# A change to a kernel

A Trainium2 kernel in raw Bass. Each change is traced through the code before it is run; then its result is given, and at the end why.

## The inputs

From the reference program:

~~~python
kernel_name = 'mk_decoder_postln_d1_seqx_r8_016e7c'
~~~

The reference program's inputs, by name, type and shape:

~~~text
x: float32 [16, 128, 256]
ctx_2048: float32 [16, 128, 256]
L0_attn_Wq: float32 [2048, 256]
L0_attn_Wk: float32 [2048, 256]
L0_attn_Wv: float32 [2048, 256]
L0_attn_Wa: float32 [2048, 256]
L0_attn_ba: float32 [2048]
L0_attn_Wb: float32 [16, 256]
L0_attn_bb: float32 [16]
L0_attn_Wg: float32 [2048, 256]
L0_attn_Wo: float32 [256, 2048]
L0_attn_qc_w: float32 [2048, 1, 4]
L0_attn_qc_b: float32 [2048]
L0_attn_kc_w: float32 [2048, 1, 4]
L0_attn_kc_b: float32 [2048]
L0_attn_vc_w: float32 [2048, 1, 4]
L0_attn_vc_b: float32 [2048]
L0_attn_ln_g: float32 [128]
L0_attn_ln_b: float32 [128]
L0_xattn_ssm_kernel: float32 [16, 256]
L0_xattn_D: float32 [16]
L0_ffn_gate_weight: float32 [64, 256]
L0_ffn_Wg: float32 [64, 176, 256]
L0_ffn_Wu: float32 [64, 176, 256]
L0_ffn_Wd: float32 [64, 256, 176]
L0_ffn_Sg: float32 [352, 256]
L0_ffn_Su: float32 [352, 256]
L0_ffn_Sd: float32 [256, 352]
~~~

## The kernel

This version passes the check below. Parts that the changes do not touch are left out, as marked.

~~~python
from contextlib import ExitStack
import concourse.bass as bass
import numpy as np
from concourse import mybir
FP32 = mybir.dt.float32
BF16 = mybir.dt.bfloat16
INT32 = mybir.dt.int32
UINT32 = mybir.dt.uint32
ALU = mybir.AluOpType
ACT = mybir.ActivationFunctionType
AXIS_X = mybir.AxisListType.X
P = 128
B, T, D = 16, 128, 256
H, DH = 16, 128
# ... lines 15 to 18 left out
DMA = 16
C = 16
NCHUNK = T // C
# ... lines 22 to 32 left out
    def sem(self, name):
        self.sems.append(self.ctx.enter_context(self.nc.semaphore(name)))
        return self.sems[-1]
def clear(nc, sems):
    numbers = sorted(s.num for s in sems)
    assert numbers == list(range(numbers[0], numbers[-1] + 1))
# ... lines 39 to 42 left out
def projections(nc, xT, w_heads, waT, ba, wbT, bb_col, bb_row, a_dram, bv_dram, gram_dram, beta_dram):
    QB = 4
    NQ = B // QB
    KINDS = 3
    UNITS = NQ * KINDS
    K_SCALE, Q_SCALE = 1.0 / DH, float(DH) ** -0.5
    SET = 4
    SETS = H // SET
    with ExitStack() as ctx:
# ... lines 52 to 71 left out
        gram = [m.sb(f"p1_gram{i}", [P, QB, NCHUNK, 2, C]) for i in range(2)]
        bv = [m.sb(f"p1_bv{i}", [P, QB, P]) for i in range(2)]
# ... lines 74 to 81 left out
        made = m.sem("p1_made")
# ... lines 83 to 98 left out
        gram_out, bv_out, a_out = ([m.sem(f"p1_{n}_out{i}") for i in range(2)] for n in ("gram", "bv", "a"))
# ... lines 100 to 107 left out
        def _(sp):
# ... lines 109 to 115 left out
            sp.dma_start(beta_dram.rearrange("b h t -> h b t"),
                         beta_h[:].rearrange("h (b t) -> h b t", b=B)).then_inc(beta_out, DMA)
            with sp.Fori(0, SETS) as hs:
                for j in range(SET):
                    h = hs * SET + j
                    for n in range(NQ):
# ... lines 122 to 125 left out
                        sp.dma_start(a_dram[j * NQ + n, bass.ds(hs * SET, SET), :, :].rearrange("h t i -> t h i"),
                                     dec[i][:]).then_inc(a_out[i], DMA)
                        sp.wait_ge(bv_cp, at)
                        sp.dma_start(bv_dram[b0:b0 + QB, bass.ds(h, 1), :, :].rearrange("b h t i -> t (b h) i"),
                                     bv[i][:]).then_inc(bv_out[i], DMA)
                        sp.wait_ge(gram_k_cp, at)
                        sp.wait_ge(gram_q_cp, at)
                        sp.dma_start(gram_dram[b0:b0 + QB, :, :, bass.ds(h, 1), :].rearrange("b c t h e -> t (b c) (h e)"),
                                     gram[i][:].rearrange("p b c s e -> p (b c) (s e)")).then_inc(gram_out[i], DMA)
# ... lines 135 to 142 left out
        def _(pool):
# ... lines 144 to 151 left out
            with pool.Fori(0, SETS) as hs:
                for j in range(SET):
                    for u in range(UNITS):
                        n, kind = divmod(u, KINDS)
                        at = hs * (SET * UNITS) + j * UNITS + u + 1
# ... lines 157 to 163 left out
                    pool.wait_ge(proj_done, hs * (SET * UNITS) + (j + 1) * UNITS)
                    pool.wait_ge(conv_done, hs * (SET * UNITS) + (j + 1) * UNITS)
# ... lines 166 to 170 left out
        def _(pe):
# ... lines 172 to 185 left out
            def project(hs, j, n):
                for kind in range(KINDS):
                    u = n * KINDS + kind
                    if not first_units(hs, j, u):
                        pe.wait_ge(conv_done, hs * (SET * UNITS) + j * UNITS + u - 3)
# ... lines 191 to 203 left out
            def grams(hs, j, n):
                at = hs * (SET * NQ) + j * NQ + n
                pe.wait_ge(silu_done, hs * (SET * UNITS) + j * UNITS + (n + 1) * KINDS)
# ... lines 207 to 215 left out
            def head(hs, j):
                for n in range(NQ):
                    if n + 1 < NQ:
                        project(hs, j, n + 1)
                    elif not last_head(hs, j):
# ... lines 221 to 234 left out
        def _(act):
# ... lines 236 to 241 left out
            def first_tap(hs, j, u):
                h = hs * 2 + j
                kind = u % KINDS
                at = hs * (SET * UNITS) + j * UNITS + u
# ... lines 246 to 251 left out
            def sigmoid(hs, j, u):
                at = hs * (SET * UNITS) + j * UNITS + u
# ... lines 254 to 256 left out
                else:
                    act.wait_ge(silu_done, hs * (SET * UNITS))
                nc.scalar.activation(sig[u % 2][:], y[u % 4][:], ACT.Sigmoid).then_inc(sig_done, 1)
            def copies(hs, j, n):
# ... lines 261 to 267 left out
                for half, scale, done in ((0, K_SCALE, gram_k_cp), (1, Q_SCALE, gram_q_cp)):
                    nc.scalar.activation(gram[i][:, :, :, half, :],
                                         ps_gram[:, :, half * T:(half + 1) * T].rearrange("p b (c s) -> p b c s", c=NCHUNK),
                                         ACT.Copy, scale=scale).then_inc(done, 1)
            def head(hs, j):
                for n in range(NQ):
                    for kind in range(KINDS):
# ... lines 275 to 277 left out
                        elif not last_head(hs, j):
# ... lines 279 to 288 left out
        def _(dve):
# ... lines 290 to 313 left out
            assert at == SPLIT, at
            dve.wait_ge(beta_sig, 2)
            def conv(hs, j, u):
                kind = u % KINDS
                at = hs * (SET * UNITS) + j * UNITS + u
                dve.wait_ge(y_init, at + 1)
                yv = y[u % 4][:].rearrange("p (b t) -> p b t", b=QB)
                pv = ps_proj[u % 4][:].rearrange("p (b t) -> p b t", b=QB)
                for s in range(1, TAPS):
                    if s > 1:
                        dve.wait_ge(tap, at * 2 + s - 1)
                    nc.vector.scalar_tensor_tensor(
                        out=yv[:, :, s:], in0=pv[:, :, 0:T - s],
                        scalar=par[j % 2][:, kind, TAPS - 1 - s:TAPS - s],
                        in1=yv[:, :, s:], op0=ALU.mult, op1=ALU.add).then_inc(
                            tap if s < TAPS - 1 else conv_done, 1)
            def head(hs, j):
                for n in range(NQ):
                    for kind in range(KINDS):
                        if n + 1 < NQ:
                            conv(hs, j, (n + 1) * KINDS + kind)
                        elif not last_head(hs, j):
                            conv(*next_head(hs, j), kind)
                    at = hs * (SET * NQ) + j * NQ + n
                    dve.wait_ge(gram_done, at + 1)
                    dve.wait_ge(bv_out[n % 2], hs * (SET * NQ // 2 * DMA) + (j * NQ + n) // 2 * DMA)
                    for b in range(QB):
                        last = nc.vector.tensor_scalar(
                            bv[n % 2][:, b, :], ps_v[:, b, :],
                            beta_t[:, n * QB + b, bass.ds(hs * SET + j, 1)], None, ALU.mult)
                    last.then_inc(bv_cp, 1)
            for kind in range(KINDS):
                conv(0, 0, kind)
            with dve.Fori(0, SETS - 1) as hs:
                for j in range(SET):
                    head(hs, j)
            for j in range(SET):
# ... lines 351 to 357 stand in the diff
    UB = H // HU
    UNITS = BG * UB
    NTURN = 3
    QUADS = HU // 4
    HALF = C // 2
    OLD = T - 2 * C
    ROUNDS = NCHUNK - 1
    PIECE = 2 * C
    LEAVES = GR * NCHUNK
    NZ = 2
    NS = 2
    ZB = BG // 2
    PAIRS = HALF * (HALF + 1) // 2
    DO = 4
    NDO = 2
# ... lines 373 to 380 stand in the diff
        zo = [m.sb(f"p2_zo{g}", [P, 2, C, DH]) for g in range(GR)]
        dec = [m.sb(f"p2_dec{half}", [P, HALF, DH]) for half in range(2)]
        gd = [m.sb(f"p2_gd{g}", [P, C, 2 * C]) for g in range(GR)]
        beta = [m.sb(f"p2_beta{g}", [P, C]) for g in range(GR)]
        w = [m.sb(f"p2_w{g}", [P, C + 1, DH]) for g in range(GR)]
        ws = [m.sb(f"p2_ws{i}", [P, HALF - 1, DH]) for i in range(NW)]
        pp = m.sb("p2_pp", [P, HALF, DH])
        turned = [m.sb(f"p2_turned{i}", [C + OLD, HU, DH]) for i in range(NTURN)]
        gcol = [m.sb(f"p2_gcol{i}", [C + OLD, HU, 2 * C]) for i in range(NTURN)]
        sums = [m.sb(f"p2_sums{i}", [P, UB * QUADS, DH]) for i in range(NS)]
        ident = m.sb("p2_ident", [P, P])
        diag_o = [m.sb(f"p2_diag_o{i}", [P, DO, P]) for i in range(NDO)]
        near_w = m.sb("p2_near_w", [P, BG, DH])
        near_g = m.sb("p2_near_g", [P, BG, 2, H, HALF])
        near_t = m.sb("p2_near_t", [DH, BG, H, HALF])
        ps_z = [m.ps(f"p2_ps_z{i}", [P, UB * QUADS, DH]) for i in range(NZ)]
        NN = 2
        ps_n = [m.ps(f"p2_ps_n{i}", [DH, BG // 2, H * HALF]) for i in range(NN)]
        ps_x = m.ps("p2_ps_x", [P, 2, 4, DH])
        ps_o = [m.ps(f"p2_ps_o{i}", [P, 4, DH]) for i in range(2)]
        zo_zero = m.sem("p2_zo_zero")
        cleared = m.sem("p2_cleared")
        lo_in = m.sem("p2_lo_in")
        hi_in = m.sem("p2_hi_in")
        bv_in = [m.sem(f"p2_bv_in{g}") for g in range(GR)]
        gd_in = [m.sem(f"p2_gd_in{g}") for g in range(GR)]
        step_done = m.sem("p2_step_done")
        half_done = m.sem("p2_half_done")
        leaf_done = m.sem("p2_leaf_done")
        near_in = [m.sem(f"p2_near_in{i}") for i in range(2)]
        near_g_in = m.sem("p2_near_g_in")
        near_mm = m.sem("p2_near_mm")
        near_cp = m.sem("p2_near_cp")
        x_done = m.sem("p2_x_done")
        x_read = m.sem("p2_x_read")
        diag_o_made = m.sem("p2_diag_o_made")
        pair_mm = m.sem("p2_pair_mm")
        o_bank = m.sem("p2_o_bank")
        o_cp = m.sem("p2_o_cp")
        o_out = [m.sem(f"p2_o_out{g}") for g in range(GR)]
        hist_done = [m.sem(f"p2_hist_done{g}") for g in range(GR)]
        kept = [m.sem(f"p2_kept{g}") for g in range(GR)]
        turned_in = [m.sem(f"p2_turned_in{i}") for i in range(NTURN)]
        mm_done = m.sem("p2_mm_done")
        u_saved = [m.sem(f"p2_u_saved{g}") for g in range(GR)]
# ... lines 426 to 432 stand in the diff
        def scale_ops(half, k):
            return 0 if k % 4 != 3 else 1 if half == 0 else 3 if k == 3 else 0
        MIDDLE = 2 + 1 + HALF + 1 + 2
        HALF_STEPS = [sum(step_ops(half, k) + scale_ops(half, k) for k in range(HALF)) for half in range(2)]
        STEPS = sum(HALF_STEPS) + MIDDLE + 1
        def rows_at(at, s):
            half, k = divmod(s, HALF)
            before = (HALF_STEPS[0] + MIDDLE) * half + sum(step_ops(half, x) + scale_ops(half, x) for x in range(k))
            return at * STEPS + before + step_ops(half, k)
        def scaled_at(at, bank):
            half, k = bank // 2, 3 if bank > 1 else bank * 4 + 3
            return rows_at(at, half * HALF + k) + scale_ops(half, k)
        def pairs_at(at, s):
            half, k = divmod(s, HALF)
            return (at * 2 + half) * PAIRS + k * (k + 1) // 2
        def state(g, s):
            half, k = divmod(s, HALF)
            return ws[k % NW] if k < HALF - 1 else w[g][:, 1 + half * HALF:1 + (half + 1) * HALF, :]
        def pieces(c):
            return [(r, min(PIECE, c * C - r)) for r in range(0, c * C, PIECE)]
        def carried(c):
            return sum(len(pieces(before)) for before in range(c))
        def loads(n):
            return sum(3 if x % UNITS < NTURN else 2 for x in range(n % NTURN, n + 1, NTURN))
        def seq_rows(dram, g, t0, n):
            return dram[g * BG:(g + 1) * BG, :, bass.ds(t0, n), :].rearrange("b h t i -> (b h) t i")
        @block.vector
        def _(dve):
            for g in range(GR):
                nc.vector.memset(zo[g][:], 0.0).then_inc(zo_zero, 1)
            def leaf(c, g):
                at = c * GR + g
                base = at * STEPS
                count = [0]
                def done(ins):
                    count[0] += 1
                    ins.then_inc(step_done, 1)
                    return count[0]
                def after(n):
                    if n:
                        dve.wait_ge(step_done, base + n)
                def mul(out, in0, in1):
                    return done(nc.vector.tensor_tensor(out=out, in0=in0, in1=in1, op=ALU.mult))
                def add(out, in0, in1):
                    return done(nc.vector.tensor_tensor(out=out, in0=in0, in1=in1, op=ALU.add))
                def add_scaled(acc, row, scalar):
                    return done(nc.vector.scalar_tensor_tensor(out=acc, in0=row, scalar=scalar, in1=acc,
                                                               op0=ALU.mult, op1=ALU.add))
                def gram(half, r, s):
                    return gd[g][:, half * HALF + r, s:s + 1]
                dve.wait_ge(lo_in, c * (GR * DMA) + (g + 1) * DMA)
                dve.wait_ge(bv_in[g], c * DMA + DMA)
# ... lines 485 to 491 stand in the diff
                    new = state(g, s)
                    z_at = 0
                    if k:
                        old, side = state(g, s - 1), zo[g][:, 0, s - 1, :]
                        after(p_at)
                        z_at = mul(z, z, pp[:, k - 1, :])
                    if half == 0:
                        if k == 0:
                            p_at = done(nc.vector.tensor_copy(pp[:, 0, :], dec[0][:, 0, :]))
                        else:
                            p_at = mul(pp[:, k, :], pp[:, k - 1, :], dec[0][:, k, :])
                    if k == 0 and at + half:
                        dve.wait_ge(pair_mm, pairs_at(at, s) - HALF)
                    elif 2 <= k < HALF - 1:
                        dve.wait_ge(pair_mm, pairs_at(at, s - 1))
                    if k:
                        after(max(w_at, u_at))
                        w_at = mul(new[:, 0:k, :], old[:, 0:k, :], dec[half][:, k:k + 1, :].broadcast_to([P, k, DH]))
                    side_at = 0
                    for r in range(k):
                        if k >= CHAINS and r % 2:
                            after(side_at)
                            if r == 1:
                                side_at = done(nc.vector.tensor_scalar(side, old[:, r, :], gram(half, r, s), None, ALU.mult))
                            else:
                                side_at = add_scaled(side, old[:, r, :], gram(half, r, s))
                        else:
                            after(z_at)
                            z_at = add_scaled(z, old[:, r, :], gram(half, r, s))
                    if k >= CHAINS:
# ... lines 522 to 524 left out
                    u_at = done(nc.vector.scalar_tensor_tensor(
                        out=new[:, k, :], in0=z, scalar=beta[g][:, s:s + 1], in1=w[g][:, 1 + s, :],
                        op0=ALU.mult, op1=ALU.subtract, reverse1=True))
                    assert base + u_at == rows_at(at, s), (u_at, rows_at(at, s) - base)
                    return p_at, w_at, u_at
                p_at = w_at = u_at = o_at = 0
                for k in range(HALF):
                    p_at, w_at, u_at = step(0, k, p_at, w_at, u_at)
                    if k % 4 == 3:
# ... lines 534 to 537 left out
                        rows = slice(k - 3, k + 1)
                        o_at = mul(zo[g][:, 1, rows, :], zo[g][:, 1, rows, :], pp[:, rows, :])
                        assert base + o_at == scaled_at(at, k // 4)
                after(o_at)
                for f in range(2):
                    h_at = mul(zo[g][:, f, HALF:, :], zo[g][:, f, HALF:, :], pp[:, HALF - 1:HALF, :].broadcast_to([P, HALF, DH]))
                w_at = done(nc.vector.tensor_copy(w[g][:, 0, :], pp[:, HALF - 1, :]))
                dve.wait_ge(hi_in, c * (GR * DMA) + (g + 1) * DMA)
# ... lines 546 to 551 left out
                d_at = mul(zo[g][:, 0, 0, :], pp[:, HALF - 1, :], w[g][:, 0, :])
                if 0 < c < ROUNDS:
                    after(d_at)
                    dve.wait_ge(kept[g], c * 2)
                    for r0, rows in pieces(c):
                        nc.vector.tensor_tensor(out=hist[g][:, r0:r0 + rows], in0=hist[g][:, r0:r0 + rows],
                                                in1=zo[g][:, 0, 0:1, :].broadcast_to([P, rows, DH]),
                                                op=ALU.mult).then_inc(hist_done[g], 1)
                after(h_at)
                for q in range(2):
                    dve.wait_ge(x_done, at * BANKS + q + 1)
                    rows = slice(HALF + q * 4, HALF + q * 4 + 4)
                    z_at = add(zo[g][:, 0, rows, :], zo[g][:, 0, rows, :], ps_x[:, q])
# ... lines 565 to 568 left out
                for k in range(HALF):
                    p_at, w_at, u_at = step(1, k, p_at, w_at, u_at)
                    if k == 3:
                        dve.wait_ge(x_done, at * BANKS + BANKS)
                        for q in range(2):
                            rows = slice(HALF + q * 4, HALF + q * 4 + 4)
                            o_at = add(zo[g][:, 1, rows, :], zo[g][:, 1, rows, :], ps_x[:, q])
                        after(o_at)
                        dve.sem_inc(x_read, 1)
                        o_at = mul(zo[g][:, 1, HALF:, :], zo[g][:, 1, HALF:, :], pp[:])
                        assert base + o_at == scaled_at(at, 2)
                after(max(d_at, u_at))
                mul(zo[g][:, 0, 1:1 + HALF, :], w[g][:, 1:1 + HALF, :], pp[:, HALF - 1:HALF, :].broadcast_to([P, HALF, DH]))
                assert count[0] == STEPS, (count[0], STEPS)
                after(count[0])
                if 0 < c < ROUNDS:
                    dve.wait_ge(hist_done[g], carried(c + 1))
                dve.sem_inc(leaf_done, 1)
            for c in range(NCHUNK):
                for g in range(GR):
                    leaf(c, g)
        @block.gpsimd
        def _(pool):
            def load_half(at, half):
                c, g = divmod(at, GR)
                pool.dma_start(dec[half][:], seq_rows(a_dram, g, c * C + half * HALF, HALF)).then_inc((lo_in, hi_in)[half], DMA)
            def load_gram(c, g):
                pool.dma_start(w[g][:, 1:, :], seq_rows(bv_dram, g, c * C, C)).then_inc(bv_in[g], DMA)
                for b in range(BG):
                    pool.dma_start(gd[g][b * H:(b + 1) * H], gram_dram[g * BG + b, c, c * C:(c + 1) * C]
                                   .rearrange("t h e -> h t e")).then_inc(gd_in[g], DMA)
                pool.dma_start(beta[g][:], beta_dram[g * BG:(g + 1) * BG, :, bass.ds(c * C, C)]
                               .rearrange("b h t -> (b h) t")).then_inc(gd_in[g], DMA)
            def store_o(at):
                g = at % GR
                pool.wait_ge(o_cp, (at + 1) * BANKS)
                pool.dma_start(seq_rows(o_dram, g, at // GR * C, C)[:, :, 0:DH], zo[g][:, 1]).then_inc(o_out[g], DMA)
            def send_rows(at):
                g = at % GR
# ... lines 608 to 610 left out
                for b in range(BG):
                    pool.dma_start(near_w[:, b, :], w[g][b * H:(b + 1) * H, 1:1 + HALF, :]).then_inc(near_in[b // ZB], DMA)
            def load_near(at):
                c, g = divmod(at, GR)
                if at:
                    pool.wait_ge(near_mm, at * BANKS)
                for h in range(H):
                    for f in range(2):
                        e0 = f * C + HALF
                        pool.dma_start(near_g[h * HALF:(h + 1) * HALF, :, f, h, :],
                                       gram_dram[g * BG:(g + 1) * BG, c, c * C:c * C + HALF, h, e0:e0 + HALF]
                                       .rearrange("b r e -> r b e")).then_inc(near_g_in, DMA)
            load_half(0, 0)
            load_gram(0, 0)
            load_half(0, 1)
            load_gram(0, 1)
            for i in range(NTURN):
                nc.gpsimd.memset(turned[i][:], 0.0).then_inc(cleared, 1)
                nc.gpsimd.memset(gcol[i][:], 0.0).then_inc(cleared, 1)
            nc.gpsimd.memset(near_g[:], 0.0).then_inc(cleared, 1)
            nc.gpsimd.memset(ident[:], 0.0).then_inc(cleared, 1)
            pool.wait_ge(cleared, 2 * NTURN + 2)
            nc.gpsimd.affine_select(out=ident[:], in_=ident[:], compare_op=ALU.not_equal, fill=1.0, base=0,
                                    pattern=[[-1, P]], channel_multiplier=1).then_inc(cleared, 1)
            pool.wait_ge(cleared, 2 * NTURN + 3)
            load_near(0)
            for at in range(LEAVES):
                c, g = divmod(at, GR)
                if at:
                    store_o(at - 1)
                send_rows(at)
                if at + 1 < LEAVES:
                    load_half(at + 1, 0)
                    load_near(at + 1)
                    pool.wait_ge(leaf_done, at + 1)
                    load_half(at + 1, 1)
                if c < ROUNDS:
                    pool.wait_ge(u_saved[g], (c + 1) * 2 * DMA)
                    if c + 1 < ROUNDS:
                        pool.wait_ge(kept[g], (c + 1) * 2)
                    pool.wait_ge(pair_mm, (at + 1) * 2 * PAIRS)
                    for i in range(2):
                        pool.wait_ge(near_in[i], (at + 1) * ZB * DMA)
                    load_gram(c + 1, g)
# ... lines 655 to 662 stand in the diff
                return hist_dram[g, r0:r0 + n].rearrange("r p i -> p r i")
            sp.wait_ge(cleared, 2 * NTURN + 3)
            for at in range(ROUNDS * GR):
                c, g = divmod(at, GR)
                rows = (c + 1) * C
                known = c * C if c else HALF
                def load_columns(u):
                    n = at * UNITS + u
                    b, h0 = u // UB, u % UB * HU
                    if n >= NTURN:
                        sp.wait_ge(mm_done, n - NTURN + 1)
                    sp.dma_start(gcol[n % NTURN][0:rows], gram_dram[g * BG + b, c + 1, 0:rows, h0:h0 + HU]).then_inc(
                        turned_in[n % NTURN], DMA)
                def load_rows(u, r0, r1):
                    n = at * UNITS + u
                    sp.dma_start(turned[n % NTURN][r0:r1], hist_dram[g, r0:r1, u * HU:(u + 1) * HU]).then_inc(
                        turned_in[n % NTURN], DMA)
                for j, (r0, n) in enumerate(pieces(c)):
                    sp.wait_ge(hist_done[g], carried(c) + j + 1)
                    sp.dma_start(by_seq(g, r0, n), hist[g][:, r0:r0 + n]).then_inc(hist_saved[g], DMA)
                for u in range(NTURN):
                    load_columns(u)
                    if c:
                        sp.wait_ge(hist_saved[g], carried(c + 1) * DMA)
                        load_rows(u, 0, known)
                sp.wait_ge(leaf_done, at + 1)
                sp.dma_start(by_seq(g, c * C, HALF), zo[g][:, 0, 1:1 + HALF, :]).then_inc(u_saved[g], DMA)
                sp.dma_start(by_seq(g, c * C + HALF, HALF), w[g][:, 1 + HALF:, :]).then_inc(u_saved[g], DMA)
                sp.wait_ge(u_saved[g], (c + 1) * 2 * DMA)
                for u in range(NTURN):
                    if not c:
                        load_rows(u, 0, known)
                    load_rows(u, known, rows)
# ... lines 696 to 709 stand in the diff
            def history(at, u):
                n = at * UNITS + u
                k = n // UB
                pe.wait_ge(turned_in[n % NTURN], loads(n) * DMA)
                if k >= NZ:
                    pe.wait_ge(z_cp, k - NZ + 1)
                for q in range(QUADS):
                    for h in range(4):
                        last = nc.tensor.matmul(ps_z[k % NZ][h * 2 * C:(h + 1) * 2 * C, u % UB * QUADS + q, :],
                                                gcol[n % NTURN][:, q * 4 + h, :], turned[n % NTURN][:, q * 4 + h, :],
                                                start=True, stop=True)
                last.then_inc(mm_done, 1)
            def near_product(at, f):
                for k in range(NN):
                    if f == 0:
                        pe.wait_ge(near_in[k], (at + 1) * ZB * DMA)
                    if at or f:
                        pe.wait_ge(near_cp, at * BANKS + f * NN + k - NN + 1)
                    for j in range(ZB):
                        b = k * ZB + j
                        last = nc.tensor.matmul(ps_n[k][:, j, :], near_w[:, b, :],
                                                near_g[:, b, f].rearrange("p h e -> p (h e)"), start=True, stop=True)
                    last.then_inc(near_mm, 1)
            def near_turn(at, f):
                pe.wait_ge(near_cp, at * BANKS + (f + 1) * NN)
                if at or f:
                    pe.wait_ge(x_read, at * 2 + f)
                turn = near_t[:].rearrange("p b h e -> p (b h) e")
                for e in range(HALF):
                    ins = nc.tensor.transpose(ps_x[:, e // 4, e % 4, :], turn[:, :, e], ident[:])
                    if e % 4 == 3:
                        ins.then_inc(x_done, 1)
            def own_rows(at, s):
                g = at % GR
                half, k = divmod(s, HALF)
                bank = at * BANKS + s // 4
                if s % 4 == 0 and bank >= 2:
                    pe.wait_ge(o_cp, bank - 1)
                pe.wait_ge(step_done, rows_at(at, s))
                rows = state(g, s)
                for r in range(k + 1):
                    p = pairs_at(at, s) + r
                    pe.wait_ge(diag_o_made, p // DO + 1)
                    nc.tensor.matmul(ps_o[s // 4 % 2][:, s % 4, :], diag_o[p // DO % NDO][:, p % DO, :], rows[:, r, :],
                                     start=(s % 4 == 0 and r == 0), stop=False).then_inc(pair_mm, 1)
                if s % 4 == 3:
                    pe.wait_ge(step_done, scaled_at(at, s // 4))
                    nc.tensor.matmul(ps_o[s // 4 % 2][:].rearrange("p s i -> p (s i)"), ident[:],
                                     zo[g][:, 1, s - 3:s + 1, :].rearrange("p s i -> p (s i)"),
                                     start=False, stop=True).then_inc(o_bank, 1)
# ... lines 760 to 780 stand in the diff
            def diagonals(n):
                for p in range(n * DO, (n + 1) * DO):
                    at, rest = divmod(p, 2 * PAIRS)
                    c, g = divmod(at, GR)
                    half, q = divmod(rest, PAIRS)
                    k = max(x for x in range(HALF) if x * (x + 1) // 2 <= q)
                    r = half * HALF + q - k * (k + 1) // 2
                    s = C + half * HALF + k
                    if p % DO == 0:
                        act.wait_ge(gd_in[g], (c + 1) * (BG + 1) * DMA)
                        if n >= NDO:
                            act.wait_ge(pair_mm, (n - NDO + 1) * DO)
                    last = nc.scalar.activation(diag_o[n % NDO][:, p % DO, :], ident[:], ACT.Copy, scale=gd[g][:, r, s:s + 1])
                last.then_inc(diag_o_made, 1)
            def batch_row(at, b):
                g = at % GR
# ... lines 797 to 807 stand in the diff
                for k in range(NN):
                    act.wait_ge(near_mm, at * BANKS + f * NN + k + 1)
                    nc.scalar.copy(near_t[:, k * ZB:(k + 1) * ZB].rearrange("p b h e -> p b (h e)"),
                                   ps_n[k][:]).then_inc(near_cp, 1)
            def finished(at, bank):
                g = at % GR
                act.wait_ge(o_bank, at * BANKS + bank + 1)
                nc.scalar.copy(zo[g][:, 1, bank * 4:(bank + 1) * 4, :], ps_o[bank % 2][:]).then_inc(o_cp, 1)
            def keep(at):
                c, g = divmod(at, GR)
                act.wait_ge(leaf_done, at + 1)
                nc.scalar.copy(hist[g][:, c * C:c * C + HALF, :], zo[g][:, 0, 1:1 + HALF, :]).then_inc(kept[g], 1)
                nc.scalar.copy(hist[g][:, c * C + HALF:(c + 1) * C, :], w[g][:, 1 + HALF:, :]).then_inc(kept[g], 1)
            made = 0
            for at in range(LEAVES):
                units = UNITS if 0 < at <= ROUNDS * GR else 0
                b = 0
                def past(s, made):
                    half, k = divmod(s, HALF)
                    until = min((at * 2 + half) * (PAIRS // DO) + (k + 1) * (k + 2) // 2 // DO + NDO, LEAVES * 2 * PAIRS // DO)
                    for n in range(made, until):
                        diagonals(n)
                    if s % 4 == 3:
                        finished(at, s // 4)
# ... lines 832 to 849 stand in the diff
    def __init__(self, eng, sem, base):
        self.eng, self.sem, self.base, self.n = eng, sem, base, 0
    def done(self, ins):
        ins.then_inc(self.sem, 1)
        self.n += 1
        return self.n
    def after(self, n):
        self.eng.wait_ge(self.sem, self.base + n)
def moments(nc, st, stats, mean, var, tmp, width):
    me, ce, mo, co = (stats[:, :, i] for i in (1, 2, 4, 5))
    diff = st.done(nc.vector.tensor_tensor(out=tmp, in0=me, in1=mo, op=ALU.subtract))
    total = st.done(nc.vector.tensor_tensor(out=mean, in0=me, in1=mo, op=ALU.add))
    m2 = st.done(nc.vector.tensor_tensor(out=var, in0=ce, in1=co, op=ALU.add))
    st.after(diff)
    square = st.done(nc.vector.scalar_tensor_tensor(out=tmp, in0=tmp, scalar=0.25, in1=tmp, op0=ALU.mult, op1=ALU.mult))
    st.after(total)
    half = st.done(nc.vector.tensor_scalar(mean, mean, 0.5, None, ALU.mult))
    st.after(m2)
    scaled = st.done(nc.vector.tensor_scalar(var, var, 1.0 / width, EPS, ALU.mult, ALU.add))
    st.after(max(square, half, scaled))
    st.after(st.done(nc.vector.tensor_tensor(out=var, in0=var, in1=tmp, op=ALU.add)))
MOMENT_STEPS = 7
def attention_out(nc, x, xT, o_dram, wgT, woT, ln_g, ln_b, x1_dram, x1T_dram):
    PB = 2
    PAIRS = B // PB
    HEADS4 = H // 4
    with ExitStack() as ctx:
        m = Pool(nc, ctx)
        xT_sb = m.sb("p3_xT", [P, KT, TOK])
        wg = m.sb("p3_wg", [P, KT, H * DH])
        wo = m.sb("p3_wo", [DH, H, D])
        lg, lb = m.sb("p3_lg", [DH, 1]), m.sb("p3_lb", [DH, 1])
        ident = m.sb("p3_ident", [P, P])
        neg_half = m.sb("p3_neg_half", [P, H])
        o = [m.sb(f"p3_o{b}", [T, H, DH]) for b in range(PB)]
        xr = [m.sb(f"p3_x{b}", [T, D]) for b in range(PB)]
        on = [m.sb(f"p3_on{b}", [T, H, DH]) for b in range(PB)]
# ... lines 887 to 890 left out
        gate = [m.sb(f"p3_gate{j}", [DH, H, PB, T]) for j in range(2)]
        y = [m.sb(f"p3_y{b}", [DH, H, T]) for b in range(PB)]
# ... lines 893 to 897 left out
        ps_g = [m.ps(f"p3_ps_g{i}", [DH, 2, PB * T]) for i in range(2)]
        ps_t = [m.ps(f"p3_ps_t{i}", [DH, 4, T]) for i in range(2)]
# ... lines 900 to 903 left out
        made = m.sem("p3_made")
# ... lines 905 to 922 left out
        def _(sp):
            sp.dma_start(xT_sb[:], xT.rearrange("(k p) t -> p k t", p=P)).then_inc(gate_in, DMA)
            sp.dma_start(wg[:], wgT.rearrange("(k p) c -> p k c", p=P)).then_inc(gate_in, DMA)
            for b in range(PB):
                sp.dma_start(o[b][:], o_dram[b, :, :, 0:DH].rearrange("h t i -> t h i")).then_inc(o_in[b], DMA)
            sp.dma_start(lg[:], ln_g).then_inc(consts, DMA)
            sp.dma_start(lb[:], ln_b).then_inc(consts, DMA)
            sp.dma_start(wo[:], woT.rearrange("(h i) n -> i h n", i=DH)).then_inc(consts, DMA)
            for b in range(PB):
                sp.dma_start(xr[b][:], x[b]).then_inc(x_in[b], DMA)
            with sp.Fori(1, PAIRS) as p:
                row = sp.snap(p * PB)
                for b in range(PB):
                    sp.wait_ge(normed, (p - 1) * PB + b + 1)
                    sp.dma_start(o[b][:], o_dram[bass.ds(row + b, 1), :, :, 0:DH].rearrange("a h t i -> t (a h) i")).then_inc(o_in[b], DMA)
# ... lines 938 to 975 left out
        def _(pe):
            pe.wait_ge(gate_in, 2 * DMA)
            pe.wait_ge(made, 3)
            def gates(p):
                for g in range(H // 2):
                    if not isinstance(p, int) or p * (H // 2) + g >= 2:
                        pe.wait_ge(gate_sig, p * (H // 2) + g - 1)
                    for e in range(2):
                        for k in range(KT):
                            last = nc.tensor.matmul(ps_g[g % 2][:, e, :], wg[:, k, (2 * g + e) * DH:(2 * g + e + 1) * DH],
# ... lines 986 to 1068 left out
        def _(dve):
            def normalize(p, st):
                for b in range(PB):
# ... lines 1072 to 1075 left out
                    moments(nc, st, stats[b][:], hm[b][:], hr[b][:], ht[b][:], DH)
# ... lines 1077 to 1112 left out
            assert st.n == STEPS, (st.n, STEPS)
# ... lines 1114 to 1118 left out
def long_conv(nc, ctxR, kpad, dcol, x1_dram, x1T_dram, kz_dram, x2_dram, x2T_dram):
    HPAIR = HK // 2
    PAIRC = HD2 * HD2
    with ExitStack() as ctx:
# ... lines 1123 to 1142 left out
        made = m.sem("p4_made")
# ... lines 1144 to 1237 left out
        def _(dve):
# ... lines 1239 to 1257 left out
            with dve.Fori(0, B // 2) as p:
# ... lines 1259 to 1275 left out
                assert st.n == ROW_STEPS
# ... lines 1277 to 1290 left out
def experts(nc, x2_dram, x2T_dram, gwT, sguT, sdT, wguT, wdT, buf_dram, eo_dram, out):
# ... lines 1292 to 1296 left out
    with ExitStack() as outer:
# ... lines 1298 to 1638 left out
        with ExitStack() as ctx:
# ... lines 1640 to 1671 left out
            def _(dve):
                n_row = 2 * (1 + TOPK) + MOMENT_STEPS
                with dve.Fori(0, NT // NG) as q:
# ... lines 1675 to 1697 left out
                            dve.wait_ge(summed, q * NG + g + 1)
                            done = st.done(nc.vector.bn_stats(out=rstats[:, b, :], in_=ysum[b][:]))
                        st.after(done)
                        moments(nc, st, rstats[:], rm[:], rr[:], rt[:], D)
                        dve.sem_inc(row_var, 1)
                        dve.wait_ge(row_rstd, q * (NG // 2) + p + 1)
                        for b, (y, sh, g) in enumerate(pair):
                            dve.wait_ge(y_out[b], q * (NG // 2 * DMA) + p * DMA)
                            nc.vector.tensor_scalar(yf[b][:], ysum[b][:], rm[:, b:b + 1], rr[:, b:b + 1], ALU.subtract,
                                                    ALU.mult).then_inc(y_ready, 1)
                    assert st.n == 2 * n_row, (st.n, n_row)
            @block.sync
            def _(sp):
                with sp.Fori(0, NT // 2) as p:
                    row = sp.snap(p * 2)
                    for b in range(2):
                        sp.wait_ge(y_ready, p * 2 + b + 1)
                        sp.dma_start(out[bass.ds(row + b, 1)].rearrange("a t n -> (a t) n"), yf[b][:]).then_inc(y_out[b], DMA)
                for b in range(2):
                    sp.wait_ge(y_out[b], DMA * NT // 2)
INPUTS = ("x", "xT", "w_heads", "waT", "ba", "wbT", "bb_col", "bb_row", "wgT", "woT", "ln_g", "ln_b", "ctxR", "kpad", "dcol",
          "gwT", "sguT", "sdT", "wguT", "wdT")
def decoder_layer(nc, i, out):
    def scratch(name, *shape):
        return nc.dram_tensor(name, list(shape), FP32).ap()
    a, bv = scratch("decays", B, H, T, DH), scratch("beta_v", B, H, T, DH)
    gram, beta = scratch("gram", B, NCHUNK, T, H, 2 * C), scratch("beta", B, H, T)
    hist = scratch("history", 2, T - C, P, DH)
    o = scratch("heads_out", B, H, T, DH + 32)
# ... lines 1727 to 1733 stand in the diff
            scratch("expert_in", SLOTS, D), scratch("expert_out", SLOTS, D), out)
def host_layout(i):
    def c(a):
        return np.ascontiguousarray(a)
    x = np.asarray(i["x"])
    g = {k[len("L0_attn_"):]: np.asarray(v) for k, v in i.items() if k.startswith("L0_attn_")}
    w = np.stack([g[n].reshape(H, P, KT, P) for n in ("Wk", "Wq", "Wv")])
    par = np.stack([np.concatenate([g[n + "_w"][:, 0, :], g[n + "_b"][:, None]], 1).reshape(H, P, TAPS + 1)
                    for n in ("kc", "qc", "vc")])
    ctx = np.asarray(i["ctx_2048"]).reshape(B, P, KT, P)[:, :, :, ::-1].transpose(3, 2, 0, 1)
    kpad = np.zeros((HK, 3 * P), np.float32)
    kpad[:, P - 1:P - 1 + D] = np.asarray(i["L0_xattn_ssm_kernel"])
    f = {k[len("L0_ffn_"):]: np.asarray(v) for k, v in i.items() if k.startswith("L0_ffn_")}
    wgu = np.stack([f["Wg"], f["Wu"]]).reshape(2, E, M, KT, P).transpose(1, 4, 3, 0, 2).reshape(E, P, -1)
    wd = f["Wd"].reshape(E, D, 2, M // 2).transpose(0, 3, 2, 1).reshape(E, M // 2, -1)
    sgu = np.stack([f["Sg"], f["Su"]]).reshape(2, MS, KT, P).transpose(3, 2, 0, 1)
    sd = f["Sd"].reshape(D, MS // (M // 2), M // 2).transpose(2, 1, 0)
    return dict(
        gwT=c(f["gate_weight"].T), sguT=c(sgu), sdT=c(sd), wguT=c(wgu), wdT=c(wd),
        ctxR=c(ctx), kpad=kpad, dcol=c(np.asarray(i["L0_xattn_D"])[:, None]),
        xT=c(x.reshape(TOK, D).T), w_heads=c(np.concatenate([w.transpose(1, 4, 3, 0, 2).reshape(H, P, -1), par.transpose(1, 2, 0, 3).reshape(H, P, -1)], 2)),
        ba=c(g["ba"][None, :]), wbT=c(g["Wb"].T), bb_col=c(g["bb"][:, None]), bb_row=c(g["bb"][None, :]),
        x=c(x), waT=c(g["Wa"].T), wgT=c(g["Wg"].T), woT=c(g["Wo"].T), ln_g=c(g["ln_g"][:, None]), ln_b=c(g["ln_b"][:, None]),
    )
def kernel(**inputs):
    import concourse.bacc as bacc
    from concourse.bass_utils import run_bass_kernel_spmd
    laid = host_layout(inputs)
    nc = bacc.Bacc("TRN2", target_bir_lowering=False, num_devices=1)
    handles = {n: nc.dram_tensor(f"in_{n}", laid[n].shape, mybir.dt.from_np(laid[n].dtype), kind="ExternalInput").ap()
# ... lines 1764 to 1768 left out
~~~

## The check

Each version is built for the chip and then run in the instruction-level simulator with its race detector on. The run must end, and the outputs must be finite and agree with the reference within bounds. A version can fail by a data race, a semaphore race, a deadlock, NaN or inf, wrong values, a read of memory that it has not written, or a refusal by the build. The simulator fills memory that was never written with NaN and refuses most reads of bytes that still belong to an earlier tile.

## Change 1, to the kernel above

~~~diff
--- before.py
+++ after.py
@@ -351,7 +351,7 @@
                 head(SETS - 1, j)
         used = m.sems
     clear(nc, used)
-def recurrence(nc, a_dram, bv_dram, gram_dram, beta_dram, hist_dram, sums_dram, o_dram):
+def recurrence(nc, a_dram, bv_dram, gram_dram, beta_dram, hist_dram, o_dram):
     GR = 2
     BG = B // GR
     HU = H // 2
@@ -373,8 +373,8 @@
     NW = 2
     BANKS = 4
     CHAINS = 4
-    UNITS_AFTER = (0, 0, 1, 2, 2, 2, 3, 3)
-    UNITS_NEAR = UNITS - sum(UNITS_AFTER)
+    UNITS_AFTER = (0, 0, 0, 0, 1, 1, 2, 4, 2, 1, 1, 1, 1, 1, 1, 0)
+    assert sum(UNITS_AFTER) == UNITS
     with ExitStack() as ctx:
         m = Pool(nc, ctx)
         hist = [m.sb(f"p2_hist{g}", [P, OLD, DH]) for g in range(GR)]
@@ -426,7 +426,6 @@
         hist_saved = [m.sem(f"p2_hist_saved{g}") for g in range(GR)]
         z_cp = m.sem("p2_z_cp")
         z_out = [m.sem(f"p2_z_out{i}") for i in range(NS)]
-        zo_in = [m.sem(f"p2_zo_in{g}") for g in range(GR)]
         block = ctx.enter_context(nc.Block())
         def step_ops(half, k):
             return (1 + k if k else 0) + (1 if k >= CHAINS else 0) + (1 if half == 0 else 0) + (1 if k else 0) + 1
@@ -485,7 +484,8 @@
                 dve.wait_ge(gd_in[g], (c + 1) * (BG + 1) * DMA)
                 dve.wait_ge(zo_zero, GR)
                 if c:
-                    dve.wait_ge(zo_in[g], c * (2 * DMA))
+                    for i in range(NS):
+                        dve.wait_ge(z_out[i], (at - GR + 1) * (BG // NS * UB * QUADS * DMA))
                 def step(half, k, p_at, w_at, u_at):
                     s = half * HALF + k
                     z = zo[g][:, 0, s, :]
@@ -655,8 +655,6 @@
             store_o(LEAVES - 1)
             for g in range(GR):
                 pool.wait_ge(o_out[g], DMA * NCHUNK)
-            for i in range(NS):
-                pool.wait_ge(z_out[i], GR * ROUNDS * (BG // NS) * DMA)
         @block.sync
         def _(sp):
             def by_seq(g, r0, n):
@@ -696,14 +694,6 @@
                 for u in range(NTURN, UNITS):
                     load_columns(u)
                     load_rows(u, 0, rows)
-                sp.wait_ge(o_out[g], (c + 1) * DMA)
-                if c + 1 < ROUNDS:
-                    sp.wait_ge(kept[g], (c + 1) * 2)
-                for half in range(2):
-                    seqs = slice(half * ZB * H, (half + 1) * ZB * H)
-                    for i in range(NS):
-                        sp.wait_ge(z_out[i], (at * (BG // NS) + (half + 1) * (ZB // NS)) * DMA)
-                    sp.dma_start(zo[g][seqs].rearrange("p f s i -> p (f s) i"), sums_dram[g, seqs]).then_inc(zo_in[g], DMA)
         @block.tensor
         def _(pe):
             pe.wait_ge(cleared, 2 * NTURN + 3)
@@ -760,21 +750,17 @@
             for at in range(LEAVES):
                 units = UNITS if 0 < at <= ROUNDS * GR else 0
                 u = 0
-                for s in range(HALF):
+                for s in range(C):
+                    if s == HALF:
+                        pe.wait_ge(near_g_in, (at + 1) * 2 * H * DMA)
+                        near_product(at, 0)
+                        near_turn(at, 0)
+                        near_product(at, 1)
+                        near_turn(at, 1)
                     own_rows(at, s)
                     while u < min(units, sum(UNITS_AFTER[:s + 1])):
                         history(at - 1, u)
                         u += 1
-                pe.wait_ge(near_g_in, (at + 1) * 2 * H * DMA)
-                near_product(at, 0)
-                near_turn(at, 0)
-                near_product(at, 1)
-                while u < units:
-                    history(at - 1, u)
-                    u += 1
-                near_turn(at, 1)
-                for s in range(HALF, C):
-                    own_rows(at, s)
         @block.scalar
         def _(act):
             act.wait_ge(cleared, 2 * NTURN + 3)
@@ -797,11 +783,18 @@
                 k = at * BG + b
                 act.wait_ge(mm_done, (k + 1) * UB)
                 if k >= NS:
-                    act.wait_ge(z_out[k % NS], k // NS * DMA)
+                    act.wait_ge(z_out[k % NS], k // NS * (UB * QUADS * DMA))
                 nc.scalar.copy(sums[k % NS][:], ps_z[k % NZ][:]).then_inc(z_cp, 1)
                 act.wait_ge(z_cp, k + 1)
-                act.dma_start(sums_dram[g, b * H:(b + 1) * H].rearrange("(q h) e i -> (h e) q i", h=4),
-                              sums[k % NS][:]).then_inc(z_out[k % NS], DMA)
+                if b == 0:
+                    act.wait_ge(u_saved[g], (at // GR + 1) * 2 * DMA)
+                    act.wait_ge(o_out[g], (at // GR + 1) * DMA)
+                    if at // GR + 1 < ROUNDS:
+                        act.wait_ge(kept[g], (at // GR + 1) * 2)
+                for q in range(UB * QUADS):
+                    p0 = b * H + q * 4
+                    act.dma_start(zo[g][p0:p0 + 4].rearrange("p f s i -> p (f s i)"),
+                                  sums[k % NS][:, q, :]).then_inc(z_out[k % NS], DMA)
             def near_rows(at, f):
                 if at or f:
                     act.wait_ge(x_done, at * BANKS + f * 2)
@@ -832,18 +825,14 @@
                     return max(made, until)
                 if 0 < at <= (ROUNDS - 1) * GR:
                     keep(at - 1)
-                for s in range(HALF):
+                for s in range(C):
+                    if s == HALF:
+                        near_rows(at, 0)
+                        near_rows(at, 1)
                     made = past(s, made)
                     while (b + 1) * UB <= min(units, sum(UNITS_AFTER[:s + 1])):
                         batch_row(at - 1, b)
                         b += 1
-                near_rows(at, 0)
-                near_rows(at, 1)
-                while b * UB < units:
-                    batch_row(at - 1, b)
-                    b += 1
-                for s in range(HALF, C):
-                    made = past(s, made)
         used = m.sems
     clear(nc, used)
 class Steps:
@@ -1727,7 +1716,7 @@
     x1, x1T = scratch("x1", B, T, D), scratch("x1T", D, TOK)
     x2, x2T = scratch("x2", B, T, D), scratch("x2T", D, TOK)
     projections(nc, i["xT"], i["w_heads"], i["waT"], i["ba"], i["wbT"], i["bb_col"], i["bb_row"], a, bv, gram, beta)
-    recurrence(nc, a, bv, gram, beta, hist, scratch("history_sums", 2, P, 2 * C, DH), o)
+    recurrence(nc, a, bv, gram, beta, hist, o)
     attention_out(nc, i["x"], i["xT"], o, i["wgT"], i["woT"], i["ln_g"], i["ln_b"], x1, x1T)
     long_conv(nc, i["ctxR"], i["kpad"], i["dcol"], x1, x1T, scratch("filters", HK, 3 * P), x2, x2T)
     experts(nc, x2, x2T, i["gwT"], i["sguT"], i["sdT"], i["wguT"], i["wdT"],
~~~

### Trace

1. Hunks in order.
- `recurrence` loses `sums_dram`.
- `UNITS_AFTER` grows to 16 entries, and `UNITS_NEAR` goes.
- `zo_in` goes.
- DVE's leaf start waits on both `z_out` instead.
- The pool's final `z_out` waits go.
- SP loses its `o_out`, `kept` and `z_out` waits and the load of `zo`.
- PE spreads `history` over all 16 steps, with the near work at `s == HALF`.
- ACT's `batch_row` waits in units of 64, adds waits at `b == 0`, and sends four SBUF-to-SBUF DMAs from `sums` into `zo`.
- ACT's main loop gets the same order as PE's.
- The call loses the scratch tensor.

2. Constants. GR=2, BG=8, HU=8, UB=2, UNITS=16, QUADS=2, NS=NZ=2, ROUNDS=7, LEAVES=16. The entries of `UNITS_AFTER` sum to 0+0+0+0+1+1+2+4+2+1+1+1+1+1+1+0 = 16, so the assert holds. Running totals from s=4 are 1, 2, 4, 8, 10, 11, 12, 13, 14, 15, 16, 16.

3. Does the new DMA place the right bytes? PE writes `ps_z[...][h*2*C:(h+1)*2*C, u % UB * QUADS + q, :]`. Partition h*32+e of column q therefore holds head q*4+h, row e=(f,s). The destination is `zo[g][p0:p0+4]` with p0=b*16+q*4, flattened as (h, f s i). Both sides hold 16384 elements in the order h, e, i. The removed `"(q h) e i -> (h e) q i"` gave the same mapping.

4. Is [4, 4096] against [128, 128] legal? `near_w[:, b, :]` is [128,128] and is filled from `w[g][b*H:(b+1)*H, 1:1+HALF, :]`, which is [16,8,128], so `dma_start` takes unequal shapes of one size. The Trainium skill warns that an SBUF-side DMA pattern whose later dim steps whole partitions mis-addresses. As written, each pattern here has partitions in dim 0 only. If the builder re-split the source as 4x32x128 the rule would bite; the printed lines show no such split, and the `near_w` copy has the same partition mismatch on its destination. A small doubt stays. Per engine there are few descriptors of 512 bytes, far from 65,535, and ACT is an issuer allowed to start DMAs.

5. Counts on `z_out`. Each batch row adds 4*16=64, and each slot gets 4 rows per leaf, hence 256. DVE waits `(at - GR + 1) * (4*4*16)`: at=2 gives 256 (leaf 0's history), at=3 gives 512, at=15 gives 3584, which is all 14 leaves. ACT's reuse wait `k // NS * 64` covers every earlier row of that slot: k=2 waits 64, k=3 waits 64, k=111 waits 3520. Could later increments meet DVE's wait early? A slot's next row is issued only after the full count of the former, so the value is exact. The Trainium skill says only the full increment means that all engines' data landed; each threshold is the full total of the DMAs issued so far on that slot.

6. Does the DMA overwrite live `zo[g]`? `batch_row(x, 0)` runs in ACT's loop x+1. Readers of leaf x's `zo[g]`:
- SP's store, closed by `u_saved[g]` at (c+1)*32.
- `store_o(x)`, closed by `o_out[g]` at (c+1)*16.
- `keep(x)`, closed by `kept` at (c+1)*2. `keep` covers leaves 0 to 11, that is c≤5, matching the `c+1 < ROUNDS` guard.
- PE's `zo[g][:, 1, ...]` operand, finished before `o_bank`, then `o_cp`, then `o_out`.
- DVE's `hist` product, and its last multiply, which writes `zo[g]`, before `leaf_done`, which SP awaits before the stores.
Rows b=1 to 7 follow on the same issuer after the waits. DVE meanwhile works on the other g.

7. `sums`: `wait_ge(z_cp, k + 1)` orders the copy before the DMAs, and the reuse wait orders the DMAs before the next copy.

8. Removed SP waits: what else hung on them? SP writes `hist_dram[g]` pieces at leaf `at`, while `load_rows` of at-2 read the same rows. The pieces wait for `hist_done[g]`, which follows DVE's leaf-start `z_out` wait, which follows ACT's `mm_done`, which follows PE's `turned_in` for every unit of at-2. So those reads have landed. DVE's in-place `hist[g]` product against SP's earlier read of `hist[g]`: SP waits `hist_saved` before `load_rows`, and the same chain reaches DVE. The new loads into `turned` keep their `mm_done` wait.

9. Removed pool waits at the end: DVE at leaves 14 and 15 waits for 13*256 and 14*256, so the last total is reached before the block ends.

10. Deadlock between PE and ACT within one leaf? PE's batch k needs `z_cp` k-1.
- s=5 and s=6 finish batches 0 and 1, needing only the previous leaf's rows, the last of which ACT issued at s=14.
- At s=7, batches 2 and 3 need rows 0 and 1. ACT issues them after `past(5)` and `past(6)`.
- At s=8, units 8 and 9 need row 2. ACT issues rows 2 and 3 after `past(7)`, before `near_rows`.
- At s=11, unit 12 needs row 4 (ACT s=8). At s=13, unit 14 needs row 5 (ACT s=10).
`past(6)` makes diagonals up to n=8, which needs `pair_mm` 28, the pairs of s≤6. `past(5)` needs 20 of 21. `past(7)` needs 36. PE issues each such row before its history of that step, so ACT never needs a PE step beyond its own.

11. Near work: PE runs product 0, turn 0, product 1, turn 1. ACT's `near_rows(at,0)` feeds turn 0; `near_rows(at,1)` waits x_done at*4+2 from it. Turn 1 waits `x_read` at*2+1. DVE's second `ps_x` read precedes half 1; its increment stands in lines 565-568, which are left out. PE's earlier order had the same dependency before half 1. No half-1 step of DVE is needed for turn 1 under that reading.

12. Deadlock through pool? ACT's b=0 row in loop x+1 needs `store_o(x)`, issued first in pool's loop x+1. Before it, `load_gram` needs `kept`, set by `keep(x)` at the start of ACT's loop x+1, plus `u_saved` and `pair_mm` of leaf x. Then `load_near(x+2)` needs PE's near products of x+1, behind 8 history units, whose rows need from pool only `store_o(x)`, already issued. SP's loads depend on `leaf_done` of x and on `mm_done`. No cycle is found.

13. Early overwrite in DVE's new leaf: its first write to `zo[g]` follows the `z_out` wait, so nothing reads stale bytes. PSUM: `ps_z` reuse is held by `z_cp`, and its banks are apart from `ps_o`, so an open `ps_o` group is undisturbed.

14. The riskiest access is the DMA into `zo[g][p0:p0+4]`, closed by the waits at `b == 0` before it and DVE's `z_out` wait after it. The remaining doubt is the builder's handling of the unequal shapes. The version is expected to pass.

Verdict before the run: it passes the check (chance of passing: 83 in 100).

### Result

The version passed the check. It also gave the right result on a Trainium2 chip.

## Why change 1 passed

A near version failed with a semaphore race:

~~~text
SemaphoreRace: Activation (I-16653) waits for semaphore $164 p2_zo_in0 >= 64, which can be met by Activation (I-16614) (incremented it to 16), Activation (I-16615) (incremented it to 32), Activation (I-16616) (incremented it to 48), Activation (I-16617) (incremented it to 64) and also by Activation (I-16633) (incremented it to 80), Activation (I-16634) (incremented it to 96), Activation (I-16635) (incremented it to 112), Activation (I-16636) (incremented it to 128): on hardware the wait may pass after either.
~~~

From that version to this one:

~~~diff
--- before.py
+++ after.py
@@ -426,5 +426,5 @@
         hist_saved = [m.sem(f"p2_hist_saved{g}") for g in range(GR)]
         z_cp = m.sem("p2_z_cp")
-        zo_in = [m.sem(f"p2_zo_in{g}") for g in range(GR)]
+        z_out = [m.sem(f"p2_z_out{i}") for i in range(NS)]
         block = ctx.enter_context(nc.Block())
         def step_ops(half, k):
@@ -485,5 +485,6 @@
                 dve.wait_ge(zo_zero, GR)
                 if c:
-                    dve.wait_ge(zo_in[g], c * (BG * UB * QUADS * DMA))
+                    for i in range(NS):
+                        dve.wait_ge(z_out[i], (at - GR + 1) * (BG // NS * UB * QUADS * DMA))
                 def step(half, k, p_at, w_at, u_at):
                     s = half * HALF + k
@@ -782,9 +783,6 @@
                 k = at * BG + b
                 act.wait_ge(mm_done, (k + 1) * UB)
-                if b >= NS:
-                    act.wait_ge(zo_in[g], (at // GR * BG + b - NS + 1) * UB * QUADS * DMA)
-                elif at:
-                    before = at - 1
-                    act.wait_ge(zo_in[before % GR], (before // GR * BG + BG - NS + b + 1) * UB * QUADS * DMA)
+                if k >= NS:
+                    act.wait_ge(z_out[k % NS], k // NS * (UB * QUADS * DMA))
                 nc.scalar.copy(sums[k % NS][:], ps_z[k % NZ][:]).then_inc(z_cp, 1)
                 act.wait_ge(z_cp, k + 1)
@@ -797,5 +795,5 @@
                     p0 = b * H + q * 4
                     act.dma_start(zo[g][p0:p0 + 4].rearrange("p f s i -> p (f s i)"),
-                                  sums[k % NS][:, q, :]).then_inc(zo_in[g], DMA)
+                                  sums[k % NS][:, q, :]).then_inc(z_out[k % NS], DMA)
             def near_rows(at, f):
                 if at or f:
~~~

The place most easily broken is the semaphore that counts the new DMAs from `sums` into `zo`. Two batch rows of one leaf are in flight at once, one per `sums` slot, four DMAs of 16 each.

The near version counted both slots on `zo_in[g]`. Its reuse wait for `b >= NS` asked for 64 at b=2, while row 0 (to 64) and row 1 (to 128) had both been issued. Nothing ordered row 1's increments after row 0's, so row 1's could fill the count while `sums[0]` was still being read. The message names this: `p2_zo_in0 >= 64`, met by I-16614 to I-16617 and also by I-16633 to I-16636.

Here `.then_inc(z_out[k % NS], DMA)` gives each slot its own semaphore, and `act.wait_ge(z_out[k % NS], k // NS * (UB * QUADS * DMA))` asks for everything issued on that slot before the next four start. DVE asks each slot for `(at - GR + 1) * 256`; row k+2 of that slot cannot be issued until row k has landed, so the threshold has one meaning.

The message names the ambiguous wait, and the Trainium skill's advice avoids it: one semaphore per in-flight slot, not one per stream.

The trace in hindsight. Step 5 decided it: per-slot totals of 64 per row and 256 per leaf, with the former row's full count awaited before the next is issued. Its question about later increments is the near version's fault.

Step 8 is loose: "follows ACT's `mm_done`" holds through `batch_row`'s `act.wait_ge(mm_done, (k + 1) * UB)`.

The result settles the doubt of steps 4 and 14 over unequal shapes: the build took `[4, 4096]` against `[128, 128]`, and the chip run gave right values. Step 11 rested on a left-out line for the `ps_x` release before half 1; the pass agrees with its reading.

To carry over. When DMAs from alternating buffer slots are given a completion semaphore, check that any increment a wait does not count is ordered after the wait or after the increments it counts, as here through one semaphore per slot and a wait for the former row's full count; a semaphore shared by two slots in flight, with neither order between them, lets one slot's increments satisfy the other's wait if that wait does not count both.
